# A change to a kernel

A Trainium2 kernel in raw Bass. Each change is traced through the code before it is run; then its result is given, and at the end why.

## The kernel

This version passes the check below. Parts that the changes do not touch are left out, as marked.

~~~python
from contextlib import ExitStack
import numpy as np
import concourse.bass as bass
from concourse import mybir
ALU = mybir.AluOpType
ACT = mybir.ActivationFunctionType
AX = mybir.AxisListType
F32, F16, BF16, I32 = mybir.dt.float32, mybir.dt.float16, mybir.dt.bfloat16, mybir.dt.int32
NP_BF16 = mybir.dt.np(BF16)
P = 128
B, C, N = 8, 64, 1024
M = 4
# ... lines 13 to 18 stand in the diff
        self.stage, self.sems = 0, []
        self.d_quant = nc.dram_tensor("d_quant", (3 * B, N), I32).ap()
        self.d_key = nc.dram_tensor("d_key", (2, B, M, N), F32).ap()
        self.d_feats = nc.dram_tensor("d_feats", (B, C, N), F32).ap()
        self.d_f = nc.dram_tensor("d_f", (B, C, N), F32).ap()
        self.d_g = nc.dram_tensor("d_g", (B, 8, M, 16, N), F16).ap()
        self.d_x1 = nc.dram_tensor("d_x1", (B * C, N), F32).ap()
class Counted:
    def __init__(self, eng, sem, start=0):
        self.eng, self.sem, self.start, self.n = eng, sem, start, 0
# ... lines 29 to 31 left out
    def then(self, ins):
        self.inc(ins)
        self.eng.wait_ge(self.sem, self.start + self.n)
# ... lines 35 to 37 left out
    def sb(name, shape, dt=F32):
        return ctx.enter_context(nc.sbuf_tensor(name + tag, shape, dt))
    def ps(name, shape, dt=F32):
        return ctx.enter_context(nc.psum_tensor(name + tag, shape, dt))
    def sem(name):
        k.sems.append(nc.alloc_semaphore(name + tag))
        return k.sems[-1]
    return sb, ps, sem
def curve_keys(k):
    nc = k.nc
    with ExitStack() as ctx:
        sb, ps, sem = placing(k, ctx)
# ... lines 50 to 83 left out
        with nc.Block() as block:
# ... lines 85 to 102 left out
            def _(pool):
                pool.iota(point[:, :], pattern=[[1, 64]], base=0, channel_multiplier=64).then_inc(s_point, 1)
                pool.memset(epsc[:, :], EPS).then_inc(s_eps, 1)
            @block.scalar
            def _(act):
                act.wait_ge(s_var, 1)
                act.wait_ge(s_eps, 1)
                act.activation(xstd[:, :], xmv[:, :, 1], ACT.Sqrt, bias=epsc[0:C, :]).then_inc(s_std, 1)
                for h in range(2):
                    act.wait_ge(s_f, 4 * h + 4)
                    act.dma_start(k.d_feats[4 * h:4 * h + 4].rearrange("b c n -> c b n"),
                                  k.F[0:C, 4 * h:4 * h + 4, :]).then_inc(s_fout, 16)
                act.wait_ge(s_fout, 32)
            @block.vector
            def _(v):
# ... lines 118 to 211 left out
                for b in range(B):
                    v.tensor_scalar(k.F[0:C, b, :], xs[:, b, :], xmv[:, b, 0:1], xrstd[:, b:b + 1],
                                    ALU.subtract, ALU.mult).then_inc(s_f, 1)
def curve_ranks(k):
# ... lines 216 to 218 left out
    with ExitStack() as ctx:
        sb, ps, sem = placing(k, ctx)
# ... lines 221 to 233 left out
        with nc.Block() as block:
            @block.sync
            def _(sp):
                sp.dma_start(rows[:, :, :], k.d_key.rearrange("h b m n -> (b m) h n")).then_inc(s_rows, 16)
                keyw = k.d_key.rearrange("h b m n -> (b m) h n")
                def load(r, i):
                    sp.dma_start(wide[:, i, :, :], bass.AP(
                        tensor=keyw.tensor, offset=keyw[bass.ds(r, 1), 0:1, 0:1].offset,
                                 ap=[[0, P], [R * N, 2], [1, N]])).then_inc(s_wide[i], 16)
                for i in range(RING):
                    load(i, i)
                with sp.Fori(0, R // RING - 1) as t:
                    for i in range(RING):
                        sp.wait_ge(s_cmp, (t * RING + i + 1) * NB)
                        load(t * RING + (RING + i), i)
            @block.tensor
            def _(pe):
                pe.wait_ge(s_rows, 16)
                for h in range(2):
                    for n in range(NB):
                        last = pe.transpose(psT[:, h, n, :], rows[:, h, n * P:(n + 1) * P], k.id32[0:R, 0:R])
                last.then_inc(s_t, 1)
            @block.vector
            def _(v):
                v.wait_ge(s_t, 1)
                v.tensor_copy(own[:, 0, :, :], psT[:, 0, :, :].rearrange("p n r -> p r n")).then_inc(s_own, 1)
                v.tensor_scalar(own[:, 1, :, :], psT[:, 1, :, :].rearrange("p n r -> p r n"), -1.0, None,
                                ALU.mult).then_inc(s_own, 1)
                v.wait_ge(s_own, 2)
                own0 = own[:, 0, :, :].rearrange("p r n -> p (r n)")
                def step(r, t, i, n, wait):
                    if wait is not None:
                        v.wait_ge(s_sign, wait)
                    v.scalar_tensor_tensor(cmp[:, n % 4, :], wide[:, i, 0, :], own0[:, bass.ds(r * NB + n, 1)],
                                           wide[:, i, 1, :], ALU.subtract, ALU.add).then_inc(s_cmp, 1)
                for i in range(RING):
                    v.wait_ge(s_wide[i], 16)
                    for n in range(NB):
                        at = i * NB + n
# ... lines 273 to 281 left out
            def _(act):
                act.wait_ge(s_own, 2)
                own1 = own[:, 1, :, :].rearrange("p r n -> p (r n)")
                tot = total[:, :, :].rearrange("p r n -> p (r n)")
                with act.Fori(0, R) as r:
                    for n in range(NB):
                        act.wait_ge(s_cmp, r * NB + (n + 1))
                        act.activation(cmp[:, n % 4, :], cmp[:, n % 4, :], ACT.Sign, bias=own1[:, bass.ds(r * NB + n, 1)],
                                       accum_out=tot[:, bass.ds(r * NB + n, 1)]).then_inc(s_sign, 1)
                act.wait_ge(s_sign, R * NB)
                act.copy(cmp[:, 0, 0:1], cmp[:, 0, 0:1]).then_inc(s_tot, 1)
def split_features(k, src, centre, wd, O):
    nc = k.nc
    with ExitStack() as ctx:
        sb, ps, sem = placing(k, ctx)
# ... lines 297 to 301 left out
        s_hi = sem("s_hi")
# ... lines 303 to 312 left out
        with nc.Block() as block:
            @block.scalar
            def _(act):
                for b in range(B):
# ... lines 317 to 320 left out
                    act.copy(hi[:, b % 2, :], src[0:C, b, :]).then_inc(s_hi, 1)
# ... lines 322 to 326 left out
                act.copy(part(B - 1, 0), psC[(B - 1) % 2][:, :].rearrange("p (n o) -> p n o", o=O)).then_inc(s_chi, 1)
            @block.vector
            def _(v):
                def rest(b):
                    v.wait_ge(s_chi, b + 1)
                    v.tensor_tensor(part(b, 1), psC[b % 2][:, :].rearrange("p (n o) -> p n o", o=O), part(b, 0),
                                    ALU.subtract).then_inc(s_clo, 1)
                for b in range(B):
                    v.wait_ge(s_hi, b + 1)
# ... lines 336 to 338 left out
                    v.tensor_tensor(lo[:, b % 2, :], src[0:C, b, :], hi[:, b % 2, :],
                                    ALU.subtract).then_inc(s_lo, 1)
# ... lines 341 to 346 left out
            def _(pool):
                for b in range(B):
                    pool.wait_ge(s_lo, b + 1)
                    if b >= 2:
                        pool.wait_ge(s_dump[b % 2], 16 * (b // 2))
                        pool.wait_ge(s_c, b - 1)
                    pool.tensor_copy(both[:, b % 2, 0, :], hi[:, b % 2, :]).then_inc(s_both, 1)
                    pool.tensor_tensor(both[:, b % 2, 1, :], hi[:, b % 2, :], lo[:, b % 2, :],
                                       ALU.add).then_inc(s_both, 1)
            @block.sync
            def _(sp):
                for b in range(B):
                    sp.wait_ge(s_both, 2 * (b + 1))
                    sp.dma_start(k.d_f[b], both[:, b % 2, 1, :]).then_inc(s_dump[b % 2], 16)
                for u in range(2):
                    sp.wait_ge(s_dump[u], 16 * (B // 2))
# ... lines 363 to 381 left out
def gather(k):
    nc = k.nc
    with ExitStack() as ctx:
        sb, ps, sem = placing(k, ctx)
# ... lines 386 to 393 left out
        with nc.Block() as block:
            @block.vector
            def _(v):
                with v.Fori(0, B) as b:
                    for j in range(M * NB):
                        v.wait_ge(s_freehot, b * (M * NB) + (j + 1))
                        v.tensor_scalar(hot[:, j % 8, :], k.ramp[:, :], rank[:, bass.ds(b * (M * NB) + j, 1)], None,
                                        ALU.is_equal).then_inc(s_hot, 1)
            @block.tensor
            def _(pe):
                pe.sem_inc(s_freehot, 8)
                fT = k.fT[:, :, :, :].rearrange("p b n c -> p (b n c)")
                with pe.Fori(0, B) as b:
                    for m in range(M):
                        pe.wait_ge(s_freeps, b * M + (m + 1))
                        for n in range(NB):
                            pe.wait_ge(s_hot, b * (M * NB) + (m * NB + n + 1))
                            for h in range(2):
                                last = pe.matmul(psG[m % 2][:, 512 * h:512 * h + 512],
                                                 fT[:, bass.ds(b * (NB * P) + n * P, P)],
# ... lines 414 to 417 left out
            def _(act):
                act.sem_inc(s_freeps, 2)
                with act.Fori(0, B) as b:
                    for m in range(M):
                        act.wait_ge(s_freehot, b * (M * NB) + ((m + 1) * NB + 8))
                        act.wait_ge(s_sent[m], b * 16 + 16)
                        act.copy(out[:, m, :], psG[m % 2][:, :]).then_inc(s_freeps, 1)
                        act.wait_ge(s_freeps, b * M + (m + 3))
                        act.dma_start(k.d_g[bass.ds(b, 1), :, m, :, :].rearrange("o q c n -> (o q) c n"),
                                      out[:, m, :]).then_inc(s_sent[m], 16)
                for m in range(M):
                    act.wait_ge(s_sent[m], 16 * B + 16)
            @block.sync
            def _(sp):
                for m in range(M):
                    sp.sem_inc(s_sent[m], 16)
def combine_weights(k, layers):
# ... lines 435 to 441 stand in the diff
            win.append(sb(f"win{i}", [P, 2, P]))
            conv.append(sb(f"conv{i}", [P, O]))
            bias.append(sb(f"bias{i}", [P, 1]))
            psN.append(ps(f"psN{i}", [P, 2, O]))
            psD.append(ps(f"psD{i}", [P, 2 * O + 1]))
        with nc.Block() as block:
            @block.sync
            def _(sp):
                for i, (w_lin, w_win, w_conv, b_lin, _, _, _, _) in enumerate(layers):
                    sp.dma_start(lin[i][:, :], w_lin).then_inc(s_w, 16)
                    sp.dma_start(win[i][:, :, :], w_win.rearrange("c (k r) -> c k r", k=2)).then_inc(s_w, 16)
                    sp.dma_start(conv[i][:, :], w_conv).then_inc(s_w, 16)
                    sp.dma_start(bias[i][:, :], b_lin).then_inc(s_w, 16)
            @block.tensor
            def _(pe):
                pe.wait_ge(s_w, 16 * 4 * len(layers))
                for i, (_, _, _, _, O, _, _, _) in enumerate(layers):
                    for c in range(2):
                        pe.matmul(psN[i][:, c, :], win[i][:, c, :], conv[i][:, :], start=True, stop=True)
                    by_curve = lin[i][:, :].rearrange("c (h r m) -> c h m r", h=2, m=M)
                    for h in range(2):
                        for m in range(M):
                            pe.matmul(psD[i][0:C, h * O:(h + 1) * O], by_curve[:, h, m, :], conv[i][:, :],
                                      start=(m == 0), stop=(m == M - 1))
                    pe.matmul(psD[i][0:O, 2 * O:2 * O + 1], conv[i][:, :], bias[i][:, :], start=True, stop=True
                              ).then_inc(s_comb, 1)
            @block.scalar
# ... lines 469 to 478 stand in the diff
STEP = 64
WIN = 20
AW = 2 * (P + 2 * GP)
SPAN = STEP + 12
PAD = 5
# ... lines 484 to 497 stand in the diff
        mkl = sb("mkl", [3 * GP, ROWS], BF16)
        mkr = sb("mkr", [3 * GP, 9, G * 4 * WIN], BF16)
        E = sb("E", [ROWS, 2, G * 2, WIN, 2], F32)
        top = sb("top", [ROWS, 2, G * 4], F32)
# ... lines 502 to 505 left out
        GWs = sb("GWs", [P, 2, 3, O], F32)
        stat = sb("stat", [O, STEPS, 2, 6], F32)
        psS = [ps(f"psS{i}", [P, 512]) for i in range(2)]
        psW = ps("psW", [P, 512])
        psA = ps("psA", [P, 2, 512])
        psY = ps("psY", [P, 2, 512])
        s_w = sem("s_w")
        s_load = [sem("s_load0"), sem("s_load1")]
        s_zero = sem("s_zero")
        s_pool = sem("s_pool")
        s_S = sem("s_S")
        s_sth = sem("s_sth")
        s_dve = sem("s_dve")
        s_sub = sem("s_sub")
        s_exp = sem("s_exp")
        s_A = sem("s_A")
        s_T = sem("s_T")
        s_AT = sem("s_AT")
        s_W = sem("s_W")
# ... lines 525 to 532 stand in the diff
        with nc.Block() as block:
            @block.sync
            def _(sp):
# ... lines 536 to 549 stand in the diff
                            at = flat[bass.ds(b * C + (32 * c + 16 * h), 16), :]
# ... lines 551 to 574 stand in the diff
                        ch.inc(pool.tensor_tensor(
                            d16[:, u, c, :, :], win,
                            fr[:, par, c, bass.ds(w, G * GP)].unsqueeze(2).to_broadcast([P, G * GP, KNN]),
                            ALU.subtract))
                    if first:
                        pool.wait_ge(s_pool, ch.start + ch.n)
                        for i in range(EDGE):
                            ch.inc(pool.tensor_tensor(
                                d16[:, u, :, i, 0:PAD - i],
                                stu[:, u, :, i + 2 * PAD:i + 2 * PAD + 1].to_broadcast([P, 2, PAD - i]),
                                fr[:, par, :, i:i + 1].to_broadcast([P, 2, PAD - i]), ALU.subtract))
                with pool.Fori(0, B // 2) as t:
# ... lines 587 to 598 stand in the diff
                        with pool.Fori(1, PER // 2) as q:
                            for u in range(2):
                                stage(b, par, 2 * q + u, u, False)
            @block.tensor
            def _(pe):
# ... lines 604 to 614 stand in the diff
                    pe.matmul(psS[u][0:ROWS, 0:NS], mkl[:, :], mk[:, bass.ds(at, NS)], start=True, stop=False)
                    for g in range(G):
                        for c in range(2):
                            for hl in range(2):
                                last = pe.matmul(psS[u][0:ROWS, 80 * g + 40 * c:80 * g + 40 * c + 40],
                                                 d16[:, u, c, GP * g:GP * g + GP, :],
                                                 sth[:, u, hl, c, GP * g:GP * g + WIN, :],
                                                 start=False, stop=(g == G - 1 and c == 1 and hl == 1))
                    last.then_inc(s_S, 1)
# ... lines 624 to 628 left out
                        last = pe.transpose(psA[:, g // 3, ROWS * (g % 3):ROWS * (g % 3) + ROWS],
                                            A[:, u, g // 2, P * (g % 2):P * (g % 2) + P], k.id32[0:ROWS, 0:ROWS])
                    last.then_inc(s_T, 1)
                def windows(n, u, first):
                    if not first:
# ... lines 634 to 642 stand in the diff
                    pe.wait_ge(s_GW, n + 1)
                    if not first:
                        pe.wait_ge(s_done, 4 * n)
                    for j, (p0, pn) in enumerate(((0, 4 * GP), (4 * GP, STEP - 4 * GP))):
                        for hl in range(2):
                            pe.matmul(psY[0:O, j, 0:pn * KNN], cf[:, bass.ds(n // 2 * (2 * O) + hl * O, O)],
                                      spread[:, u, p0 * KNN:(p0 + pn) * KNN], start=(hl == 0), stop=False)
                    for w in range(3):
                        cols = (2 * GP if w < 2 else STEP - 4 * GP) * KNN
                        at = 2 * ROWS * w if w < 2 else 0
                        last = pe.matmul(psY[0:O, w // 2, at:at + cols], GWs[:, u, w, :],
# ... lines 654 to 673 left out
                turn(STEPS - 2, 0, False)
                windows(STEPS - 1, 1, False)
                sums(STEPS - 2, 0, False)
                turn(STEPS - 1, 1, False)
# ... lines 678 to 691 stand in the diff
                    act.copy(AT[:, u, :].rearrange("p (j n) -> p j n", j=2), psA[:, :, 0:3 * ROWS]).then_inc(s_AT, 1)
                def exps(n, u):
                    act.wait_ge(s_sub, n + 1)
                    act.activation(E[:, u, :, :], E[:, u, :, :], ACT.Exp, scale=0.125).then_inc(s_exp, 1)
# ... lines 696 to 702 stand in the diff
                evacuate(0, 0)
                windows(2, 0)
                turned(0, 0)
                exps(1, 1)
# ... lines 707 to 720 left out
            @block.vector
            def _(v):
                v.memset(A[:, :, :, :], 0.0).then_inc(s_dve, 1)
                v.wait_ge(s_dve, 1)
# ... lines 725 to 731 stand in the diff
                    v.tensor_reduce(m, S, AX.X, ALU.max).then_inc(s_dve, 1)
                    v.wait_ge(s_dve, n * EV + 2)
                    v.tensor_tensor(e, S, m.unsqueeze(3).to_broadcast([ROWS, G * 2, 2, WIN]),
                                    ALU.subtract).then_inc(s_sub, 1)
                def collect(n):
                    v.wait_ge(s_Y, n + 3)
                    for j, (p0, pn) in enumerate(((0, 4 * GP), (4 * GP, STEP - 4 * GP))):
                        v.bn_stats(stat[:, :, j, :].rearrange("o n e -> o n e")[:, bass.ds(n, 1), :],
                                   psY[0:O, j, 0:pn * KNN]).then_inc(s_done, 1)
                        v.tensor_reduce(mh[:, bass.ds(n * STEP + p0, pn)],
                                        psY[0:O, j, 0:pn * KNN].rearrange("o (i a) -> o i a", a=KNN),
                                        AX.X, ALU.max).then_inc(s_done, 1)
                def weights(n, u, first):
                    v.wait_ge(s_exp, n + 1)
                    v.tensor_reduce(tot[:, u, :].rearrange("p (g h) -> p g h", h=2),
                                    E[:, u, :, :, :].rearrange("p g n h -> p g h n"), AX.X, ALU.add).then_inc(s_dve, 1)
# ... lines 748 to 753 left out
                    out = bass.AP(tensor=a.tensor, offset=a.offset,
                                  ap=[list(a.ap[0]), [AW // 2, G], [P // 2, 2], [1, 2 * WIN]])
                    r = inv[:, u, :]
                    r = bass.AP(tensor=r.tensor, offset=r.offset,
                                ap=[list(r.ap[0]), [2, G * 2], [0, WIN], [1, 2]])
                    v.tensor_tensor(out, E[:, u, :, :, :].rearrange("p g n h -> p (g n h)"), r,
                                    ALU.mult).then_inc(s_A, 1)
# ... lines 761 to 775 left out
def instance_norm(k, x, mv, hb, O):
    nc = k.nc
    with ExitStack() as ctx:
        sb, ps, sem = placing(k, ctx)
# ... lines 780 to 787 left out
        with nc.Block() as block:
            @block.scalar
            def _(act):
                act.wait_ge(s_var, 1)
                act.activation(std[0:O, :], var[0:O, :], ACT.Sqrt).then_inc(s_std, 1)
            @block.vector
            def _(v):
                ch = Counted(v, s_chain)
                v.tensor_scalar(var[0:O, :], mv[0:O, :, 1], EPS, None, ALU.add).then_inc(s_var, 1)
# ... lines 797 to 824 left out
    for _ in range(3):
# ... lines 826 to 847 left out
def points_out(k):
    nc = k.nc
    with ExitStack() as ctx:
        sb, ps, sem = placing(k, ctx)
# ... lines 852 to 862 left out
        with nc.Block() as block:
            @block.sync
            def _(sp):
                sp.dma_start(w3[:, :, :], k.given["w_conv3"].rearrange("(h p) o -> p h o", p=P)).then_inc(s_w3, 16)
                sp.dma_start(xin[:, :, :], k.given["x"].rearrange("b c n -> c b n")).then_inc(s_xin, 16)
                sp.wait_ge(s_xin, 16)
            @block.tensor
            def _(pe):
                pe.wait_ge(s_w3, 16)
                for b in range(B):
                    if b >= 2:
                        pe.wait_ge(s_ev, b - 1)
                    for h in range(2):
                        for c, src in enumerate((k.F, k.M2)):
                            last = pe.matmul(psH[b % 2][0:C, h, :], w3[:, c, :], src[:, b, 512 * h:512 * h + 512],
                                             start=(c == 0), stop=(c == 1))
                    last.then_inc(s_h, 1)
            @block.scalar
            def _(act):
                for b in range(B):
                    act.wait_ge(s_h, b + 1)
                    act.copy(x3[:, b, :].rearrange("c (h n) -> c h n", h=2), psH[b % 2][0:C, :, :]).then_inc(s_ev, 1)
            @block.vector
            def _(v):
                for b in range(B):
                    v.wait_ge(s_ev, b + 1)
                    for h in range(2):
                        v.bn_stats(st[:, b, h, :], x3[:, b, 512 * h:512 * h + 512]).then_inc(s_st, 1)
                v.wait_ge(s_st, 2 * B)
                for b in range(B):
                    v.bn_aggr(mv3[:, b, :], st[:, b, :, :])
# ... lines 894 to 896 left out
        with nc.Block() as block:
            @block.vector
            def _(v):
                for b in range(B):
                    v.tensor_tensor(x3[:, b, :], x3[:, b, :], xin[:, b, :], ALU.add).then_inc(s_add, 1)
            @block.sync
            def _(sp):
                for b in range(B):
                    sp.wait_ge(s_add, b + 1)
                    sp.dma_start(k.d_x1[C * b:C * b + C, :], x3[:, b, :]).then_inc(s_x1, 16)
                sp.wait_ge(s_x1, 16 * B)
TOK = B * C
TB = TOK // P
KC = N // P
def token_norm(k, X, xh, xl, load):
    nc = k.nc
    with ExitStack() as ctx:
        sb, ps, sem = placing(k, ctx)
        xn = sb("xn", [P, TB, N])
        st = sb("st", [P, TB, 2, 6])
        mv = sb("mv", [P, TB, 2])
# ... lines 918 to 929 left out
        s_hi = sem("s_hi")
        s_lo = sem("s_lo")
        with nc.Block() as block:
            @block.sync
            def _(sp):
                if load:
                    sp.dma_start(X[:, :, :], k.d_x1.rearrange("(t p) n -> p t n", p=P)).then_inc(s_x, 16)
            @block.vector
            def _(v):
# ... lines 939 to 945 left out
                for b in range(TB):
                    ch.inc(v.bn_aggr(mv[:, b, :], st[:, b, :, :]))
                v.wait_ge(s_chain, ch.n)
                v.tensor_scalar(var[:, :], mv[:, :, 1], EPS, None, ALU.add).then_inc(s_var, 1)
                v.wait_ge(s_std, 1)
                rsqrt(ch, v, r[:, :], t[:, :], std[:, :], var[:, :])
                for b in range(TB):
                    v.tensor_scalar(xn[:, b, :], X[:, b, :], mv[:, b, 0:1], r[:, b:b + 1],
                                    ALU.subtract, ALU.mult).then_inc(s_xn, 1)
                for c in range(KC):
                    v.wait_ge(s_hi, c + 1)
                    v.tensor_tensor(xl[:, c, :], psX[c % 4][:, :, :].rearrange("p t n -> p (t n)"), xh[:, c, :],
                                    ALU.subtract).then_inc(s_lo, 1)
            @block.scalar
            def _(act):
                act.wait_ge(s_var, 1)
                act.activation(std[:, :], var[:, :], ACT.Sqrt).then_inc(s_std, 1)
                for c in range(KC):
                    act.wait_ge(s_T, c + 1)
                    act.copy(xh[:, c, :], psX[c % 4][:, :, :].rearrange("p t n -> p (t n)")).then_inc(s_hi, 1)
            @block.tensor
            def _(pe):
                pe.wait_ge(s_xn, TB)
                for c in range(KC):
                    if c >= 4:
                        pe.wait_ge(s_lo, c - 3)
                    for b in range(TB):
                        last = pe.transpose(psX[c % 4][:, b, :], xn[:, b, c * P:(c + 1) * P], k.id32[:, :])
# ... lines 974 to 980 stand in the diff
            ch.then(v.tensor_copy(dst[p], src[p]))
            ch.then(v.tensor_tensor(src[p], src[p], dst[p], ALU.subtract))
        last = v.tensor_copy(dst[p], src[p])
        if p < 2:
            ch.then(last)
    last.then_inc(done, 1)
def attention(k, xh, xl, ctxh, ctxl):
    nc = k.nc
    with ExitStack() as ctx:
        sb, ps, sem = placing(k, ctx)
# ... lines 991 to 996 left out
        with ExitStack() as scales:
# ... lines 998 to 1001 left out
            s_zero = sem1("s_zero")
            s_sc = sem1("s_sc")
            s_chain = sem1("s_chain")
            with nc.Block() as block:
                @block.sync
                def _(sp):
                    sp.dma_start(k.pick[:, :, :], k.given["c_pick"]).then_inc(s_pick, 16)
                    parts = [k.given["sq"][:, 1024 * i:1024 * i + 1024] for i in range(4)] + [k.given["sk"], k.given["sv"]]
                    for i, src in enumerate(parts):
                        if i:
                            sp.wait_ge(s_sc, i)
                        for p in range(3):
                            sp.dma_start(raw[32 * p:32 * p + KC, :], src).then_inc(s_raw, 16)
                    sp.wait_ge(s_pick, 16)
                @block.gpsimd
                def _(pool):
                    pool.memset(sc[:, :, :], 0.0).then_inc(s_zero, 1)
                @block.vector
                def _(v):
                    v.wait_ge(s_zero, 1)
# ... lines 1022 to 1059 left out
        s_hi = sem("s_hi")
# ... lines 1061 to 1067 left out
        s_S = sem("s_S")
# ... lines 1069 to 1080 left out
        with nc.Block() as block:
            @block.sync
            def _(sp):
                def load(g, half):
                    c = slice(half * (KC // 2), (half + 1) * (KC // 2))
                    sp.dma_start(qw[:, half, :, :], k.given["qw_q"].rearrange("(c p) n -> p c n", p=P)
                                 [:, c, bass.ds(g * QC, QC)]).then_inc(s_wq[half], 16)
                    for i, w in enumerate((k.given["qw_k"], k.given["qw_v"])):
                        sp.dma_start(kvw[:, half, :, HD * i:HD * i + HD], w.rearrange("(c p) n -> p c n", p=P)
                                     [:, c, bass.ds(g * HD, HD)]).then_inc(s_wq[half], 16)
# ... lines 1091 to 1099 left out
            def _(pe):
# ... lines 1101 to 1127 left out
                def scores(g, h, first):
# ... lines 1129 to 1139 left out
                    last.then_inc(s_S, 1)
# ... lines 1141 to 1184 left out
            def _(v):
                def dequant(g, j, first=False):
# ... lines 1187 to 1193 left out
                    v.scalar_tensor_tensor(wt[:, j % 2, 0:w], (qw if o == 0 else kvw)[:, half, c % (KC // 2), :], 8.0,
                                           psB[j % 2][:, 0:w], ALU.subtract, ALU.mult).then_inc(s_deq, 1)
                def rotate(g, n, first):
# ... lines 1197 to 1206 left out
                    v.tensor_tensor(rs[H:P, n % 2, :, :], x[0:H], tb[0:H], ALU.mult).then_inc(s_rope, 1)
                def soften(g, h):
                    v.wait_ge(s_S, 2 * g + (h + 1))
                    v.tensor_reduce(top[:, h, :], psS[:, :, :], AX.X, ALU.max).then_inc(s_soft, 1)
                    v.wait_ge(s_soft, 6 * g + (h + 1))
                    v.tensor_tensor(Pr[:, h, :, :], psS[:, :, :], top[:, h, :].unsqueeze(2).to_broadcast([P, B, C]),
                                    ALU.subtract).then_inc(s_sub, 1)
                def probabilities(g, h):
                    v.wait_ge(s_exp, 2 * g + (h + 1))
                    v.tensor_reduce(tot[:, h, :], Pr[:, h, :, :], AX.X, ALU.add).then_inc(s_soft, 1)
# ... lines 1217 to 1219 left out
                    v.tensor_tensor(Pr[:, h, :, :], Pr[:, h, :, :], inv[:, h, :].unsqueeze(2).to_broadcast([P, B, C]),
                                    ALU.mult).then_inc(s_prob, 1)
# ... lines 1222 to 1255 left out
            def _(act):
                def high(g, u, j):
                    c, o, w = block_of(j)
                    act.wait_ge(s_deq, g * NBLK + (j + 1))
                    act.copy(wh[:, u, c, o:o + w], wt[:, j % 2, 0:w]).then_inc(s_hi, 1)
                def head(g, u, ahead):
# ... lines 1262 to 1267 left out
                    act.mul(vT[:, :], psP[1][:, :], 1 / WSCALE).then_inc(s_vT, 1)
                    some(2)
                    act.wait_ge(s_tr, 3 * g + 1)
                    act.copy(V[:, :, :], psT[:, :, :]).then_inc(s_V, 1)
# ... lines 1272 to 1276 left out
                    for h in range(2):
                        act.wait_ge(s_tr, 3 * g + (h + 2))
                        act.copy(PT[:, h, :, :], psT[:, :, :]).then_inc(s_PT, 1)
# ... lines 1280 to 1294 left out
            def _(pool):
                def low(g, u, j):
                    c, o, w = block_of(j)
                    pool.wait_ge(s_hi, g * NBLK + (j + 1))
                    pool.tensor_tensor(wl[:, u, c, o:o + w], wt[:, j % 2, 0:w], wh[:, u, c, o:o + w],
                                       ALU.subtract).then_inc(s_lo, 1)
                def add(g, n, first):
                    if n == 0 and not first:
                        pool.wait_ge(s_S, 2 * g)
                    pool.wait_ge(s_rope, g * ROT + (n + 1))
                    pool.tensor_tensor(kr[:, :, :] if n == 0 else qr[:, :, n - 1, :], rc[:, n % 2, :, :],
                                       rs[:, n % 2, :, :], ALU.add).then_inc(s_qk, 1)
# ... lines 1307 to 1324 left out
def out_projection(k, X, ctxh, ctxl):
    nc = k.nc
    with ExitStack() as ctx:
        sb, ps, sem = placing(k, ctx)
        OCT, W, HALF = 8, 512, NH
# ... lines 1330 to 1332 left out
        zero = sb("zero", [P, W], F16)
# ... lines 1334 to 1344 left out
        s_hi = sem("s_hi")
# ... lines 1346 to 1348 left out
        s_zero = sem("s_zero")
# ... lines 1350 to 1361 left out
        with nc.Block() as block:
            @block.sync
            def _(sp):
                for p in range(3):
                    sp.dma_start(raw[32 * p:32 * p + NH, :], k.given["so"]).then_inc(s_raw, 16)
                sp.dma_start(X[:, :, :], k.d_x1.rearrange("(t p) n -> p t n", p=P)).then_inc(s_xin, 16)
                wo = k.given["qw_o"].rearrange("(h p) n -> p h n", p=P)
                for o in range(8):
                    if o >= 2:
                        sp.wait_ge(s_deq, OCT * (o - 1))
                    sp.dma_start(ow[:, o % 2, :, :], wo[:, o % 4 * OCT:o % 4 * OCT + OCT, o // 4 * W:o // 4 * W + W]
                                 ).then_inc(s_ow[o % 2], 16)
            @block.tensor
            def _(pe):
                pickf = k.pick[:, :, :].rearrange("r h n -> r (h n)")
                cf = [c[:, :, :].rearrange("p h n -> p (h n)") for c in (ctxh, ctxl)]
                pe.sem_inc(s_mm, AHEAD)
# ... lines 1379 to 1398 left out
                pe.wait_ge(s_zero, 1)
# ... lines 1400 to 1404 left out
            def _(v):
                ch = Counted(v, s_chain)
                v.sem_inc(s_x, 1)
                v.wait_ge(s_zero, 2)
# ... lines 1409 to 1411 left out
                def each(hf, q, i, J):
# ... lines 1413 to 1416 left out
                    v.scalar_tensor_tensor(wt[:, i % AHEAD, :], ow[:, i // OCT, i % OCT, :], 8.0, psB[i % 2][:, :],
                                           ALU.subtract, ALU.mult).then_inc(s_deq, 1)
                def end(hf):
                    v.wait_ge(s_half, hf + 1)
                    for b in range(TB):
                        x = X[:, b, bass.ds(hf * W, W)]
                        v.scalar_tensor_tensor(x, psO[b][:, :], 1 / WSCALE, x, ALU.mult, ALU.add).then_inc(s_x, 1)
# ... lines 1424 to 1426 left out
            def _(act):
                def each(hf, q, i, J):
                    act.wait_ge(s_deq, J + 1)
                    act.wait_ge(s_mm, J + 1)
                    act.copy(wh[:, i % AHEAD, :], wt[:, i % AHEAD, :]).then_inc(s_hi, 1)
                blocks(act, each)
            @block.gpsimd
            def _(pool):
                pool.memset(zero[:, :], 0.0).then_inc(s_zero, 1)
                pool.memset(sc[:, :], 0.0).then_inc(s_zero, 1)
                pool.sem_inc(s_lo, AHEAD)
                def each(hf, q, i, J):
                    pool.wait_ge(s_hi, J + 1)
                    pool.tensor_tensor(wl[:, i % AHEAD, :], wt[:, i % AHEAD, :], wh[:, i % AHEAD, :],
                                       ALU.subtract).then_inc(s_lo, 1)
                blocks(pool, each)
NE, RANK = 8, 32
def feed_forward(k, X, xh, xl):
    nc = k.nc
    with ExitStack() as ctx:
        sb, ps, sem = placing(k, ctx)
# ... lines 1448 to 1472 left out
        s_w = [sem("s_w0"), sem("s_w1")]
        s_hi = sem("s_hi")
# ... lines 1475 to 1494 left out
        with nc.Block() as block:
            @block.sync
            def _(sp):
# ... lines 1498 to 1502 left out
                for c in range(KC):
                    if c >= 2:
                        sp.wait_ge(s_lo, c - 1)
                    sp.dma_start(w[:, c % 2, 0:N], k.given["ffn_WT"][c * P:(c + 1) * P, :]).then_inc(s_w[c % 2], 16)
                    sp.dma_start(w[:, c % 2, N:WA], k.given["ffn_A"][c * P:(c + 1) * P, :]).then_inc(s_w[c % 2], 16)
# ... lines 1508 to 1513 left out
            def _(act):
                for c in range(KC):
                    act.wait_ge(s_w[c % 2], 32 * (c // 2 + 1))
                    act.mul(wh[:, c, :], w[:, c % 2, :], WSCALE).then_inc(s_hi, 1)
                act.wait_ge(s_z, 1)
                act.mul(zT[:, :], psZ[:, :], 1 / WSCALE).then_inc(s_zT, 1)
                act.wait_ge(s_need, 1)
                act.activation(e[:, :, :], e[:, :, :], ACT.Exp).then_inc(s_act, 1)
                act.wait_ge(s_need, 2)
                act.activation(g[:, :, :], g[:, :, :], ACT.Sigmoid, scale=2.0).then_inc(s_act, 1)
            @block.gpsimd
            def _(pool):
                pool.wait_ge(s_mx, 1)
                pool.partition_all_reduce(mxa[:, :], mx[:, :], P, bass.bass_isa.ReduceOp.max).then_inc(s_all, 1)
# ... lines 1528 to 1565 left out
            def _(v):
                ch = Counted(v, s_chain)
                for c in range(KC):
                    v.wait_ge(s_hi, c + 1)
                    v.scalar_tensor_tensor(wl[:, c, :], w[:, c % 2, :], WSCALE, wh[:, c, :],
                                           ALU.mult, ALU.subtract).then_inc(s_lo, 1)
                v.wait_ge(s_c, 16 * 5)
                def hidden(i):
                    b, h = tiles[i]
                    v.wait_ge(s_h, i + 1)
                    v.scalar_tensor_tensor(H[:, b, 512 * h:512 * h + 512], psH[i % 4][:, :], 1 / WSCALE,
                                           bias[:, 512 * h:512 * h + 512], ALU.mult, ALU.add).then_inc(s_H, 1)
# ... lines 1578 to 1585 left out
                v.tensor_scalar(mx[:, :], one[:, 0:2], odd[:, :], None, ALU.mult).then_inc(s_mx, 1)
# ... lines 1587 to 1593 left out
                v.tensor_tensor(e[:, :, :], e[:, :, :], one[:, 6:10].unsqueeze(2).to_broadcast([P, TB, NE]),
                                ALU.subtract).then_inc(s_need, 1)
# ... lines 1596 to 1603 left out
                v.tensor_tensor(g[:, :, :], e[:, :, :], best[:, :, 1:2].to_broadcast([P, TB, NE]),
                                ALU.subtract).then_inc(s_need, 1)
# ... lines 1606 to 1610 left out
                v.tensor_tensor(g[:, :, :], g[:, :, :], one[:, 10:14].unsqueeze(2).to_broadcast([P, TB, NE]),
                                ALU.mult).then_inc(s_g, 1)
# ... lines 1613 to 1618 left out
                v.tensor_scalar(zp[:, :], zp[:, :], 0.5, None, ALU.mult).then_inc(s_zp, 1)
# ... lines 1620 to 1626 left out
                for i, (b, h) in enumerate(tiles):
                    v.wait_ge(s_dl, i + 1)
                    x = X[:, b, 512 * h:512 * h + 512]
                    v.tensor_tensor(x, x, psH[i % 4][:, :], ALU.add).then_inc(s_y, 1)
# ... lines 1631 to 1633 left out
        def _(sp):
            pairs = ((k.id32, k.given["c_id32"]), (k.id16, k.given["c_id16"]), (k.ramp, k.given["c_ramp"]))
            for dst, src in pairs:
                sp.dma_start(dst[:, :], src).then_inc(s_const, 16)
            sp.wait_ge(s_const, 16 * len(pairs))
# ... lines 1639 to 1641 left out
        def _(sp):
            sp.dma_start(k.F[C:P, :, :], k.M2[0:C, :, :]).then_inc(s_cf, 16)
            sp.wait_ge(s_cf, 16)
def build(nc, given):
    k = Kernel(nc, given)
    with ExitStack() as ctx:
        sb, ps, sem = placing(k, ctx)
        k.id32 = sb("id32", [P, P])
        k.id16 = sb("id16", [P, P], F16)
        with ExitStack() as first:
            sb, ps, sem = placing(k, first)
            k.ramp = sb("ramp", [P, N], F16)
            k.F = sb("F", [P, B, N])
            k.M2 = sb("M2", [P, B, N])
# ... lines 1656 to 1662 stand in the diff
            combine_weights(k, [(given[f"lin{i + 1}"], given[f"win{i + 1}"], given[f"w_conv{i + 1}"],
                                 given[f"b_lin{i + 1}"], O, wn[i], wd[i], hb[i]) for i, O in enumerate(outputs)])
            curve_keys(k)
            curve_ranks(k)
            for i, (O, src) in enumerate(zip(outputs, (k.F, k.M2))):
                with ExitStack() as layer:
                    sb, ps, sem = placing(k, layer)
                    centre = sb("centre", [P, B * NB, 2, O], F16)
                    with ExitStack() as turned:
                        sb, ps, sem = placing(k, turned)
                        k.fT = sb("fT", [P, B, NB, P], F16)
                        split_features(k, src, centre, wd[i], O)
                        gather(k)
                    edge_layer(k, centre, wn[i], O, k.M2[0:O, :, :], mv)
                instance_norm(k, k.M2, mv, hb[i], O)
# ... lines 1678 to 1682 left out
        with ExitStack() as second:
            sb, ps, sem = placing(k, second)
            xh = sb("xh", [P, KC, TOK], F16)
            xl = sb("xl", [P, KC, TOK], F16)
# ... lines 1687 to 1690 left out
            ctxh = sb("ctxh", [P, NH, TOK], F16)
# ... lines 1692 to 1742 left out
~~~

## The check

Each version is built for the chip and then run in the instruction-level simulator with its race detector on. The run must end, and the outputs must be finite and agree with the reference within bounds. A version can fail by a data race, a semaphore race, a deadlock, NaN or inf, wrong values, a read of memory that it has not written, or a refusal by the build. The simulator fills memory that was never written with NaN and refuses most reads of bytes that still belong to an earlier tile. The race detector takes semaphore waits and drains, with what follows from them, as order. Queue order serves between TensorE's matmuls and transposes, except in the row-tile case below; on another engine it does not order a compute instruction's write after an earlier compute instruction's read, whatever the distance. It also counts as data races, when nothing orders them, two engines on one PSUM bank and 32-partition quadrant, reads included; two matmuls from different row tiles of one tiling mode into one bank and quadrant; and two Pool instructions in which different Q7 cores both read or both write the same 16 partitions, the cores being counted from each operand's start partition. A wait on an engine's compute instruction covers its earlier compute instructions. Most reads of SBUF or PSUM bytes last written under another tensor's name are refused, padding included.

## Change 1, to the kernel above

~~~diff
--- before.py
+++ after.py
@@ -13,6 +13,7 @@
 KNN = 10
 NB = N // P
 EPS = 1e-5
+WSCALE = 256.0
 class Kernel:
     def __init__(self, nc, given):
         self.nc, self.given = nc, given
@@ -435,7 +436,7 @@
     nc = k.nc
     with ExitStack() as ctx:
         sb, ps, sem = placing(k, ctx)
-        s_w, s_comb = sem("s_w"), sem("s_comb")
+        s_w, s_comb, s_hi = sem("s_w"), sem("s_comb"), sem("s_hi")
         lin, win, conv, bias, psN, psD = [], [], [], [], [], []
         for i, (_, _, _, _, O, _, _, _) in enumerate(layers):
             lin.append(sb(f"lin{i}", [P, 2 * C * M]))
@@ -469,10 +470,16 @@
             def _(act):
                 for i, (_, _, _, _, O, wn, wd, hb) in enumerate(layers):
                     act.wait_ge(s_comb, i + 1)
-                    act.copy(wn[:, :, :], psN[i][:, :, :])
+                    act.mul(wn[:, 0, :, :], psN[i][:, :, :], WSCALE).then_inc(s_hi, 1)
                     act.copy(hb[0:O, :], psD[i][0:O, 2 * O:2 * O + 1])
                     act.copy(wd[:, 0, :], psD[i][0:C, 0:O])
                     act.mul(wd[:, 1, :], psD[i][0:C, O:2 * O], -1.0)
+            @block.vector
+            def _(v):
+                for i, (_, _, _, _, O, wn, wd, hb) in enumerate(layers):
+                    v.wait_ge(s_hi, i + 1)
+                    v.scalar_tensor_tensor(wn[:, 1, :, :], psN[i][:, :, :], WSCALE, wn[:, 0, :, :],
+                                           ALU.mult, ALU.subtract)
 G = 6
 GP = 11
 ROWS = GP * KNN
@@ -484,14 +491,14 @@
 GW = N + 16
 STEPS = B * N // STEP
 PER = N // STEP
-def edge_layer(k, centre, Wn, O, maxh, mv):
+def edge_layer(k, centre, wn, O, maxh, mv):
     nc = k.nc
     with ExitStack() as ctx:
         sb, ps, sem = placing(k, ctx)
-        Gp = sb("Gp", [P, 2, 2, 4, GW], F16)
+        Gs = sb("Gs", [P, 2, 2, 2, GW], F16)
+        none = sb("none", [P, 4], F32)
         fr = sb("fr", [P, 2, 2, N + 2], F32)
         sth = sb("sth", [P, 2, 2, 2, SPAN, 2], F16)
-        sts = sb("sts", [P, 2, 2, SPAN, 2], F32)
         stu = sb("stu", [P, 2, 2, SPAN], F32)
         d16 = sb("d16", [P, 2, 2, G * GP, KNN], F16)
         spread = sb("spread", [P, 2, STEP * KNN], F16)
@@ -525,8 +532,8 @@
         s_GW = sem("s_GW")
         s_Y = sem("s_Y")
         s_done = sem("s_done")
-        NLOAD = 8 + 4
-        PADS, EDGE, EACH = 2, 5, 4
+        NLOAD = 4 + 4
+        PADS, EDGE, EACH = 1, 5, 3
         BATCH = PADS + EDGE + EACH * PER
         def staged(n):
             return n // PER * BATCH + n % PER * EACH + (PADS + EDGE + EACH)
@@ -536,14 +543,13 @@
                 sp.dma_start(spread[:, :, :], k.given["c_spread"]).then_inc(s_w, 16)
                 sp.dma_start(mkl[:, :], k.given["c_mkl"]).then_inc(s_w, 16)
                 sp.dma_start(mkr[:, :, :], k.given["c_mkr"]).then_inc(s_w, 16)
-                sp.wait_ge(s_zero, 3)
                 def load(b, u):
                     for hl in range(2):
                         for c in range(2):
-                            for h in range(2):
-                                sp.dma_start(Gp[64 * h:64 * h + 64, u, hl, 2 * c + h, PAD:PAD + N],
-                                             k.d_g[bass.ds(b, 1), 4 * hl + 2 * c + h].rearrange("o m c n -> (o m c) n")
-                                             ).then_inc(s_load[u], 16)
+                            at = 4 * hl + 2 * c
+                            sp.dma_start(Gs[:, u, hl, c, PAD:PAD + N],
+                                         k.d_g[bass.ds(b, 1), at:at + 2].rearrange("o h m c n -> (o h m c) n")
+                                         ).then_inc(s_load[u], 16)
                     flat = k.d_f.rearrange("b c n -> (b c) n")
                     for c in range(2):
                         for h in range(2):
@@ -551,24 +557,27 @@
                             sp.dma_start(fr[64 * h:64 * h + 64, u, c, 0:N],
                                          bass.AP(tensor=at.tensor, offset=at.offset, ap=[[0, M], [N, 16], [1, N]])
                                          ).then_inc(s_load[u], 16)
+                sp.wait_ge(s_zero, 3)
                 for u in range(2):
                     load(u, u)
                 with sp.Fori(1, B // 2) as t:
                     for u in range(2):
+                        sp.wait_ge(s_sth, t * (4 * PER) + (u - 1) * (2 * PER))
                         sp.wait_ge(s_pool, t * (2 * BATCH) + (u - 1) * BATCH)
                         load(2 * t + u, u)
             @block.gpsimd
             def _(pool):
-                pool.memset(Gp[:, 0, :, :, :], 0.0).then_inc(s_zero, 1)
-                pool.memset(Gp[:, 1, :, :, :], 0.0).then_inc(s_zero, 1)
-                pool.memset(fr[:, :, :, N:N + 2], 0.0).then_inc(s_zero, 1)
+                pool.memset(Gs[:, :, :, :, 0:PAD], 0.0).then_inc(s_zero, 1)
+                pool.memset(sth[:, :, :, :, :, :], 0.0).then_inc(s_zero, 1)
+                pool.memset(none[:, :], 0.0).then_inc(s_zero, 1)
+                pool.wait_ge(s_zero, 3)
                 def stage(b, par, s, u, first):
                     n = b * PER + s
                     ch = Counted(pool, s_pool, b * BATCH + s * EACH + (PADS if first else PADS + EDGE))
                     w = s * STEP
-                    pool.wait_ge(s_sth, 2 * (n + 1))
-                    ch.then(pool.tensor_tensor(sts[:, u, :, :, :], sth[:, u, 0, :, :, :], sth[:, u, 1, :, :, :], ALU.add))
-                    ch.then(pool.tensor_tensor(stu[:, u, :, :], sts[:, u, :, :, 0], sts[:, u, :, :, 1], ALU.add))
+                    at = bass.ds(w, SPAN)
+                    ch.then(pool.tensor_tensor(stu[:, u, :, :], Gs[:, par, 0, :, at], Gs[:, par, 1, :, at], ALU.add))
+                    pool.wait_ge(s_S, n + 1)
                     for c in range(2):
                         g = stu[:, u, c, :]
                         win = bass.AP(tensor=g.tensor, offset=g.offset, ap=[list(g.ap[0]), [1, G * GP], [1, KNN]])
@@ -587,12 +596,11 @@
                     for par in range(2):
                         b = 2 * t + par
                         pool.wait_ge(s_load[par], t * (16 * NLOAD) + 16 * NLOAD)
-                        for hl in range(2):
-                            last = Gp[:, par, hl, :, PAD + N - 1:PAD + N]
-                            zero = fr[:, par, 0:1, N:N + 1].to_broadcast([P, 4, GW - PAD - N])
-                            pool.tensor_tensor(Gp[:, par, hl, :, PAD + N:GW],
-                                               last.to_broadcast([P, 4, GW - PAD - N]), zero,
-                                               ALU.add).then_inc(s_pool, 1)
+                        edge = Gs[:, par, :, :, :].rearrange("p q c n -> p (q c) n")
+                        pool.tensor_tensor(edge[:, :, PAD + N:GW],
+                                           edge[:, :, PAD + N - 1:PAD + N].to_broadcast([P, 4, GW - PAD - N]),
+                                           none[:, :].unsqueeze(2).to_broadcast([P, 4, GW - PAD - N]),
+                                           ALU.add).then_inc(s_pool, 1)
                         pool.wait_ge(s_pool, b * BATCH + PADS)
                         stage(b, par, 0, 0, True)
                         stage(b, par, 1, 1, False)
@@ -604,11 +612,13 @@
                 pe.wait_ge(s_w, 16 * 3)
                 pe.sem_inc(s_W, 2)
                 pe.sem_inc(s_Y, 2)
+                pe.sem_inc(s_S, 2)
                 mk = mkr[:, :, :].rearrange("k v n -> k (v n)")
                 cf = centre[:, :, :, :].rearrange("p b h o -> p (b h o)")
                 NS = G * 4 * WIN
                 def scores(n, u, first):
                     pe.wait_ge(s_pool, staged(n))
+                    pe.wait_ge(s_sth, 2 * (n + 1))
                     if not first:
                         pe.wait_ge(s_sub, n - 1)
                     at = (n // 2) % (PER // 2) * NS + u * NS
@@ -634,9 +644,10 @@
                         pe.wait_ge(s_GW, n)
                     for w in range(3):
                         for c in range(2):
-                            last = pe.matmul(psW[64 * c:64 * c + 64, O * w:O * w + O],
-                                             sts[:, u, c, 2 * GP * w:2 * GP * w + 32, :],
-                                             Wn[:, c, :], start=True, stop=True, skip_group_check=True)
+                            for q, (x, y) in enumerate(((0, 0), (0, 1), (1, 0))):
+                                last = pe.matmul(psW[64 * c:64 * c + 64, O * w:O * w + O],
+                                                 sth[:, u, x, c, 2 * GP * w:2 * GP * w + 32, :],
+                                                 wn[:, y, c, :], start=(q == 0), stop=(q == 2))
                     last.then_inc(s_W, 1)
                 def sums(n, u, first):
                     pe.wait_ge(s_AT, n + 1)
@@ -678,14 +689,16 @@
                 sums(STEPS - 1, 1, False)
             @block.scalar
             def _(act):
-                Gf = Gp[:, :, :, :, :].rearrange("p b h q n -> p (b h q) n")
+                Gf = Gs[:, :, :, :, :].rearrange("p b q c n -> p (b q c) n")
+                act.wait_ge(s_zero, 3)
                 def windows(n, u):
                     act.wait_ge(s_W, n + 1)
                     act.wait_ge(s_pool, n // PER * BATCH + PADS)
-                    for hl in range(2):
-                        act.copy(sth[:, u, hl, :, :, :].rearrange("p c n h -> p c h n"),
-                                 Gf[:, bass.ds(n // PER % 2 * 8 + 4 * hl, 4), bass.ds(n % PER * STEP, SPAN)]
-                                 .rearrange("p (c h) n -> p c h n", h=2)).then_inc(s_sth, 1)
+                    for h in range(2):
+                        r = slice(64 * h, 64 * h + 64)
+                        act.copy(sth[r, u, :, :, :, h].rearrange("p q c n -> p (q c) n"),
+                                 Gf[r, bass.ds(n // PER % 2 * 4, 4), bass.ds(n % PER * STEP, SPAN)]
+                                 ).then_inc(s_sth, 1)
                 def turned(n, u):
                     act.wait_ge(s_T, n + 1)
                     act.wait_ge(s_Y, n + 1)
@@ -696,7 +709,8 @@
                 def evacuate(n, u):
                     act.wait_ge(s_W, n + 3)
                     act.wait_ge(s_Y, n + 1)
-                    act.copy(GWs[:, u, :, :], psW[:, 0:3 * O].rearrange("p (w o) -> p w o", w=3)).then_inc(s_GW, 1)
+                    act.mul(GWs[:, u, :, :], psW[:, 0:3 * O].rearrange("p (w o) -> p w o", w=3), 1 / WSCALE
+                            ).then_inc(s_GW, 1)
                 windows(0, 0)
                 windows(1, 1)
                 exps(0, 0)
@@ -725,7 +739,7 @@
                 EV = 3
                 mh = maxh.rearrange("o b n -> o (b n)")
                 def soften(n, u):
-                    v.wait_ge(s_S, n + 1)
+                    v.wait_ge(s_S, n + 3)
                     S = psS[u][0:ROWS, 0:G * 4 * WIN].rearrange("p (g n h) -> p g h n", n=WIN, h=2)
                     e = E[:, u, :, :, :].rearrange("p g n h -> p g h n")
                     m = top[:, u, :].rearrange("p (g h) -> p g h", h=2)
@@ -974,7 +988,6 @@
                     last.then_inc(s_T, 1)
 NH, NKV, HD = 32, 8, 128
 REP = NH // NKV
-WSCALE = 256.0
 def split_scales(v, ch, dst, src, done):
     for p in range(3):
         for _ in range(p):
@@ -1656,7 +1669,7 @@
             k.rank = sb("rank", [P, B * M, NB])
             mv = sb("mv", [P, B, 2])
             outputs = (C, 2 * C)
-            wn = [sb(f"wn{i}", [P, 2, O]) for i, O in enumerate(outputs)]
+            wn = [sb(f"wn{i}", [P, 2, 2, O], F16) for i, O in enumerate(outputs)]
             wd = [sb(f"wd{i}", [C, 2, O]) for i, O in enumerate(outputs)]
             hb = [sb(f"hb{i}", [P, 1]) for i in range(2)]
             constants(k)
~~~

### Trace

1. The diff, hunk by hunk.
- `WSCALE = 256.0` moves to the top; its later definition goes.
- `combine_weights`: new `s_hi`; ScalarE writes `wn[:, 0]` from `psN[i]`; a new VectorE block reads `psN[i]` and writes `wn[:, 1]`.
- `edge_layer`: `Gp` becomes `Gs` [P,2,2,2,GW]; `none` is added, `sts` removed.
- `NLOAD` 12 to 8, `PADS` 2 to 1, `EACH` 4 to 3.
- SP: four 128-partition loads of `d_g`; `s_zero` wait moved; new `s_sth` wait.
- Pool: new memsets; `stu` from `Gs`; the `s_sth` wait goes, an `s_S` wait comes; one pad instruction.
- PE: `s_S` preloaded by 2; `scores` waits on `s_sth`; three F16 matmuls per `psW` group, `skip_group_check` removed.
- ScalarE: `sth` written by partition halves; `evacuate` scales by 1/WSCALE.
- VectorE: `soften` waits `s_S >= n + 3`.
- `wn` becomes F16 [P,2,2,O].

2. `psN[i]` in `combine_weights`. PE ends layer i with `then_inc(s_comb, 1)`. ScalarE waits `s_comb >= i + 1`, reads `psN[i]`, increments `s_hi`. VectorE waits `s_hi >= i + 1`, so it follows both the matmuls and ScalarE's read of that tensor. `wn[:, 0]` is written before VectorE reads it, by the same wait.
Do ScalarE's later `psD[i]` copies share a bank with VectorE's `psN[i]` read? They are unordered against it. Sizes per partition: `psN0` 2·64·4 = 512 B, `psD0` 129·4 = 516 B, `psN1` 1024 B, `psD1` 257·4 = 1028 B. The Trainium skill, PSUM — Partial Sum Buffer, states that two engines on one bank and quadrant collide, reads against reads included, even on disjoint columns. Packed end to end, `psN0` and `psD0` would share bank 0. The passing code tests that layout: PE writes `psN1` and `psD1` with no wait while ScalarE reads `psN0` on all quadrants and `psD0` on partitions 0:64. Packed, `psN1` would occupy bytes 1028 to 2052, in bank 0, a conflict the check would already have reported. Also `psD1`'s matmul outputs and `psN1`'s second one would lie near or across the bank edge. The passing result therefore implies `psN1` is apart from bank 0; whether `psN0` and `psD0` are apart rests on the allocator, which no printed line shows. Separate banks per tensor is the simplest placement that fits.

3. Counts on `s_pool`. Per stage: one `then` for `stu`, two `inc` for `d16`, so 3 = `EACH`; the first stage adds 5. BATCH = 1 + 5 + 3·16 = 54. Stage 0 starts at 1 and ends at 9 = `staged(0)` = 1+5+3. Stage 1 starts at 3 + 6 = 9 and ends at 12. Stage 15 ends at 45 + 6 + 3 = 54. Loads: 4 + 4 DMAs per batch give 128 = 16·`NLOAD`. The counts agree.

4. Who writes `Gs` before its reads? GW = 1040, PAD = 5. Columns 0:5 by the memset, 5:1029 by DMA on all 128 partitions (2·4·16 rows; `h`, `m`, `c` are adjacent in `d_g`), 1029:1040 by the pad instruction. The last window reads 960:1036, inside 1040. The new `pool.wait_ge(s_zero, 3)` covers the memsets of `Gs` and `none`; `pool.wait_ge(s_load[par], ...)` covers the loads; `pool.wait_ge(s_pool, b * BATCH + PADS)` covers the pad. The memset of `fr[..., N:N + 2]` is gone. Reads of `fr` use `ds(w, 66)`, for s = 15 columns 960:1026, so columns 1024 and 1025 are read.

5. Follow those columns. `fr` is [P,2,2,N+2]. The DMA writes `fr[64 * h:64 * h + 64, u, c, 0:N]` only. The removed line `pool.memset(fr[:, :, :, N:N + 2], 0.0)` was the sole printed writer of N:N+2, and the three memsets now target `Gs`, `sth` and `none`. The read stays: `fr[:, par, c, bass.ds(w, G * GP)]` with G·GP = 66 and w = s·64. At b = 0, s = 15, u = 1, the `d16` subtraction reads `fr[:, 0, 0, 960:1026]`. Two columns per partition were never written under the name `fr`. The sync and Pool blocks are printed whole, so no hidden writer remains there. `fr` is allocated after `gather`'s buffers, `k.fT` and the `split_features` buffers were freed: `out` alone holds 4·1024 elements, `hot` 8·1024, `fT` 16 KiB. `fr` follows `Gs` (16640 B) and `none`, so column 1024 of its first row lies about 20.7 KiB past `centre`, just beyond `fT`, where the earlier stages placed and wrote their tiles. The simulator refuses most reads of bytes last written under another name. If the bytes were fresh, they would hold NaN, and `d16` rows 64 and 65 are computed from them. Either way the version fails at stage n = 15 at the latest.

6. Does a race come before n = 15? `stu[:, u]` at n: the earlier readers are the `d16` instructions of n−2; the `then` wait of stage n−1 covers them. `d16[:, u]` at n: `pool.wait_ge(s_S, n + 1)` with preload 2 means scores up to n−2 are complete, the last readers of slot u. For n = 0 the value 1 is crossed by the preload jumping 0 to 2, the same pattern as `s_W >= n + 1` against `pe.sem_inc(s_W, 2)`; the only increment that can meet it is the preload, since scores(0) needs `staged(0)`. `soften(0)` waits 3, which is scores(0). Sound.

7. `sth`. ScalarE waits `s_zero >= 3`, then writes rows 0:64 at h = 0 and rows 64:128 at h = 1; the other halves keep the memset zeros, so the block form of the old `Gp` copy is reproduced. Rewrite at n waits `s_W >= n + 1`, PE `windows(n−2)`, which covers PE's earlier instructions; the PE call order is partly left out. PE `scores(n)` waits `s_sth >= 2(n+1)`, restoring the wait that formerly came through Pool. Index `n // PER % 2 * 4` with 4 rows matches (q c).

8. SP reload of slot u at trip t. For t = 1, u = 0: `s_sth >= 64 − 32 = 32`, all 16 windows of batch 0; `s_pool >= 54`, all Pool stages of batch 0. For u = 1: 64 and 108, batch 1. For t = 3, u = 1: 192 and 324, six batches, before loading batch 7 over batch 5. Pool's pad write for batch b+2 follows that load, hence ScalarE's reads. Closed.

9. `psW` groups. Each (w, c) group runs start, middle, stop back to back before the next opens, so a later `start` clears bits only of finished groups. Operands are F16 on both sides; the stationary is 32·2 = 64 columns. hi·hi + hi·lo + lo·hi drops only lo·lo, and `evacuate` removes the factor 256. Whether these are accepted without `skip_group_check` is not shown. SBUF shrinks overall.

10. Weighing. The read of `fr[..., 1024:1026]` with its writer removed is certain on every schedule, at step 15 of the first edge layer. The `psN`/`psD` bank question comes earlier but is only possible and depends on unseen placement. The bytes most likely belong to earlier tiles, so the forecast is a refused read of unwritten memory, with NaN as the lesser alternative.

Verdict before the run: it reads memory that it has not written, or goes out of bounds (chance of passing: 3 in 100).

### Result

The version read memory that it had not written, or went out of bounds.

~~~text
RuntimeError: Attempt to read data for sbuf tensor fr_10 (id: 59) accessed memory that's potentially conflicting with
  - hot_9 (line 40, 
~~~

## Trying a fix

Step 5 found this fault: change 1 dropped the memset of `fr[:, :, :, N:N + 2]`, and the window at s = 15 still reads columns 1024 and 1025. The message's `fr_10` is that tile, `hot_9` is `gather`'s `hot`, whose bytes lie there; the message is cut after line 40.

~~~diff
--- before.py
+++ after.py
@@ -558,5 +558,5 @@
                                          bass.AP(tensor=at.tensor, offset=at.offset, ap=[[0, M], [N, 16], [1, N]])
                                          ).then_inc(s_load[u], 16)
-                sp.wait_ge(s_zero, 3)
+                sp.wait_ge(s_zero, 4)
                 for u in range(2):
                     load(u, u)
@@ -571,5 +571,6 @@
                 pool.memset(sth[:, :, :, :, :, :], 0.0).then_inc(s_zero, 1)
                 pool.memset(none[:, :], 0.0).then_inc(s_zero, 1)
-                pool.wait_ge(s_zero, 3)
+                pool.memset(fr[:, :, :, N:N + 2], 0.0).then_inc(s_zero, 1)
+                pool.wait_ge(s_zero, 4)
                 def stage(b, par, s, u, first):
                     n = b * PER + s
@@ -691,5 +692,5 @@
             def _(act):
                 Gf = Gs[:, :, :, :, :].rearrange("p b q c n -> p (b q c) n")
-                act.wait_ge(s_zero, 3)
+                act.wait_ge(s_zero, 4)
                 def windows(n, u):
                     act.wait_ge(s_W, n + 1)
~~~

The restored memset writes both columns of both slots under the name `fr`, and Pool waits for it before any stage. The loads write only 0:N, so the zeros last through all batches. All three printed waits now count four memsets; no space is added. What remains is a fault that the early stop hid: the new `psW` groups, the waits on `s_S`, or a left-out wait. Steps 6 to 9 trace these as sound, so a pass is likely. Chance of passing: 85 in 100.

The patched version passed the check.

The pass confirms that the uncovered columns of `fr` were the fault and that the count of four in the three waits is reached; it says nothing of a chip, as the patched version was not run on one. The patch cures the fault: the bytes are written again and Pool waits for them. Of the change it takes back only the dropping of that memset. The raised waits on SP and ScalarE add a little order beyond need, since no printed line of either touches those columns; no run tested them alone. The try goes too far in saying that steps 6 to 9 trace these points as sound: step 9 left the acceptance of the groups open, step 7 rested on a call order that is partly left out, and no step could trace a left-out wait.

## Why change 1 failed

The rule is the check's: most reads of bytes last written under another tensor's name are refused, this one too. Before the change the memset gave the two columns their own bytes, ordered before the read through SP's `s_zero` wait, the loads and Pool's `s_load` wait.

Harm on a chip is not settled: the columns feed points beyond STEP = 64, which `sums` likely drops, but its moving operand is left out.

The trace in hindsight. Step 5 decided it, and its last-trip range holds. One number in it is false: 16640 + 16 + 4096 = 20752 B is about 20.3 KiB past `centre`, not 20.7 KiB; the bytes still lie past `fT`. Its placement rested on left-out shapes; the message bears it out, so the NaN alternative falls away. Step 2 rested on unseen PSUM placement, step 7 on partly left-out PE call order, step 9 on the groups being accepted without `skip_group_check`. The patched version keeps the lines that steps 2, 7 and 9 weighed, apart from the raised count of ScalarE's `s_zero` wait, so none of those doubts fails the check; that settles nothing about the chip.

To carry over. When a change removes a write, look for remaining reads of the bytes that it covered and that no other write fills first. Run sliding-window reads to their last trip, where the window can pass the range that the remaining writes fill.
